# A change to a kernel

A Trainium2 kernel in raw Bass for eight cores. Each change is traced through the code before it is run; then its result is given, and at the end why.

## The inputs

From the reference program:

~~~python
kernel_name = 'mk_seq_preln_d2_jaxref_1024_c0d6e6'
~~~

The reference program's inputs, by name, type and shape, before any split over the cores:

~~~text
L0_attn_x: float32 [16, 2048, 1024]
L0_attn_W_dq: float32 [1024, 256]
L0_attn_W_uq: float32 [256, 1024]
L0_attn_W_dkv: float32 [1024, 256]
L0_attn_W_uk: float32 [256, 1024]
L0_attn_W_uv: float32 [256, 1024]
L0_attn_W_o: float32 [1024, 1024]
L0_ffn_gate_w: float32 [1024, 8]
L0_ffn_gate_b: float32 [8]
L0_ffn_expert_w: float32 [8, 1024, 1024]
L0_ffn_expert_b: float32 [8, 1024]
L1_attn_ln_gamma: float32 [1024]
L1_attn_ln_beta: float32 [1024]
L1_attn_W_qkv: float32 [3072, 1024]
L1_attn_b_qkv: float32 [3072]
L1_attn_W_out: float32 [1024, 1024]
L1_attn_b_out: float32 [1024]
L1_ffn_Wq: float32 [1024, 1024]
L1_ffn_Wk: float32 [1024, 1024]
L1_ffn_Wv: float32 [1024, 1024]
L1_ffn_Wo: float32 [1024, 1024]
L1_ffn_Ws1: float32 [1024, 256]
L1_ffn_bs1: float32 [256]
L1_ffn_Ws2: float32 [256, 1]
L1_ffn_bs2: float32 [1]
~~~

## The kernel

This version passes the check below. Parts that the changes do not touch are left out, as marked.

~~~python
import math
import numpy as np
import concourse.bass as bass
import concourse.mybir as mybir
from concourse.bass_utils import run_bass_kernel_spmd
F32 = mybir.dt.float32
BF16 = mybir.dt.bfloat16
AF = mybir.ActivationFunctionType
ALU = mybir.AluOpType
AX = mybir.AxisListType
S = 2048
DM = 1024
# ... lines 13 to 15 left out
NE = 8
GS = 16
NT = S // 128
EPS = 1e-5
# ... lines 20 to 63 left out
    for hp in range(8):
# ... lines 65 to 95 left out
P0, P1, P2, P3, P4, P5, P6, P_END = (0, 16384, 32768, 40960, 53248, 59392,
                                     63488, 67584)
WOUT_SPLIT = 6
LAG = 1
SUM_LAG = 3
class Ev:
    def __init__(self, sem, n, by=1, off=0):
        self.sem, self.n, self.by, self.off = sem, n, by, off
    def upto(self, seq, i):
        return (seq * self.n + self.off + i + 1) * self.by
class Eng:
# ... lines 107 to 110 left out
        self.order = nc.alloc_semaphore(name + "_order")
        self.n = 0
    def wait_ge(self, ev, seq, i):
        self._at_least(ev.sem, ev.upto(seq, i))
    def after(self, n):
        self._at_least(self.order, n)
# ... lines 117 to 123 left out
    def go(self, ins):
        if self.held is not None:
            ins._wait_ge(*self.held)
            self.held = None
        return ins
    def own(self, ins):
        self.go(ins).then_inc(self.order)
        self.n += 1
        return self.n
    def dma(self, dst, src, ev):
        if self.held is not None:
            self.e.wait_ge(*self.held)
            self.held = None
        self.e.dma_start(dst, src).then_inc(ev.sem, 16)
class Plan:
    def __init__(self, causal, mm_k, mm_v, run):
        self.slots = []
        for hp in range(8):
# ... lines 142 to 153 left out
        for i in full:
            kt = self.slots[i][2]
            if kt % run:
                self.adds[i] = len(self.adds)
            if kt % run == run - 1:
                self.sums_at[i + SUM_LAG].append((self.n_runs, i))
                for j in range(run):
                    self.run_of[i - j] = self.n_runs
# ... lines 162 to 169 stand in the diff
        def proj(hp):
            k = [(("k", hp, q), j, mm_k, 1.0)
# ... lines 172 to 174 left out
            if hp == 0:
                pair, t0, t1 = 0, 0, 16
            elif hp % 2 == 1:
                pair, t0, t1 = hp // 2 + 1, 0, 8 if hp < 7 else 0
            else:
                pair, t0, t1 = hp // 2, 8, 16
            v = [(("v", pair, t), j, 2 * mm_v, 0.5)
                 for t in range(t0, t1, 2) for j in range(2 * mm_v)]
            nk = [(("nk", hp, 0), j, 4, 0.25) for j in range(4)]
            nq = [(("nq", hp, 0), j, 4, 0.25) for j in range(4)]
            nb = [(("nb", hp, 0), j, 2, 1.0 - 0.75 * j) for j in range(2)]
            h = len(v) // 2
            return k + q[:2 * mm_k] + nk + q[2 * mm_k:] + v[:h] + nq + v[h:] + nb
        def take(units, into, i):
            u = units.pop(0)
            g, j, m, cost = u
            if j == 0:
                self.groups[g] = len(self.order)
                self.order.append(g)
            if g[0] == "nb" and j == 1:
# ... lines 195 to 222 stand in the diff
        self.n_groups = len(self.order)
class Core:
    def __init__(self, nc, n_seq):
# ... lines 226 to 233 left out
        self.bn = a("bn", [128, 4 * 12], F32).ap()
        self.mv = a("mv", [128, NT * 2], F32).ap()
        self.lnv = a("lnv", [128, NT * 2], F32).ap()
        self.rs = a("rs", [128, NT * 2], F32).ap()
        self.hs = a("hs", [128, NT * 2], F32).ap()
        self.cst = a("cst", [128, 8], F32).ap()
# ... lines 240 to 253 left out
        self.psb = self.ps.bitcast(BF16)
# ... lines 255 to 267 left out
        self.out_d = nc.dram_tensor("out", [n_seq, S, DM], F32,
                                    kind="ExternalOutput").ap()
        self.plan = (Plan(True, 2, 2, 2), Plan(False, 8, 8, 4))
        self.rows_d = nc.dram_tensor("row_sums", [2, 2, 512], F32).ap()
        self.events()
    def ev(self, name, n, by=1):
        return Ev(self.nc.alloc_semaphore(name), n, by)
    def two(self, name, n0, n1, by=1):
        sem = self.nc.alloc_semaphore(name)
        return Ev(sem, n0 + n1, by), Ev(sem, n0 + n1, by, n0)
    def events(self):
        ev, two = self.ev, self.two
# ... lines 280 to 282 left out
        self.d_blo = d("blo")
# ... lines 284 to 290 stand in the diff
        self.d_w1o = d("w1o")
# ... lines 292 to 297 left out
        p0, p1 = self.plan
        self.t_sc = two("scores", p0.n, p1.n)
        self.t_ex = two("exps", p0.n, p1.n)
        self.t_cx = two("contexts", p0.n, p1.n)
# ... lines 302 to 309 left out
        self.t_cn = two("ctx_scaled", 32, 32)
        self.t_fl = two("fill", p0.n_groups, p1.n_groups)
        self.t_fe = two("fill_out", p0.n_groups, p1.n_groups)
        self.t_sq = two("squares", 64, 64)
        self.t_m8 = two("norm_cols", 16, 16)
        self.t_gv = two("guard_sq", 8, 8)
# ... lines 316 to 322 stand in the diff
        self.c_be = ev("c_be", 1)
        self.c_g, self.c_gf = ev("c_gate", 16), ev("c_gate_read", 4)
        self.c_gl, self.c_ge = ev("c_logit", 4), ev("c_gexp", 4)
        self.c_w = ev("c_w", 4)
        self.c_w16, self.c_wt, self.c_wtv = ev("c_w16", 4), ev("c_wt", 4), ev("c_wtv", 4)
        self.c_x, self.c_xe = ev("c_expert", 256), ev("c_expert_add", 256)
# ... lines 329 to 335 stand in the diff
        self.f_gt, self.f_gtv = ev("f_gt", 2), ev("f_gtv", 2)
        self.f_h, self.f_ss = ev("f_h", 1), ev("f_ss", 1)
# ... lines 338 to 346 left out
    def pl(self, off, w, p0=0, p1=128):
        return self.pool[p0:p1, off:off + w]
    def plf(self, off, w, p0=0, p1=128):
        return self.poolf[p0:p1, off // 2:off // 2 + w]
# ... lines 351 to 354 left out
    def x(self, t, c0=0, w=DM):
        return self.xres[:, t * DM + c0:t * DM + c0 + w]
    @staticmethod
    def kbuf(hp):
        return P3 + (hp % 2) * 2048
# ... lines 360 to 365 stand in the diff
    def acc(self, L, r):
# ... lines 367 to 373 left out
    def sp_row_sums(self, sp, s, L):
        for g in range(32):
# ... lines 376 to 384 left out
            if g:
                sp.wait_ge(self.t_cn[L], s, g - 1)
# ... lines 387 to 423 left out
    def pool_bv(self, po, s, pair):
        p1 = self.plan[1]
        if pair >= 2:
            po.wait_ge(self.t_fe[1], s, p1.groups[("v", pair - 2, 14)])
        else:
            po.wait_ge(self.t_fe[1], s - 1, p1.groups[("v", pair + 2, 14)])
        h = (pair % 2) * 256
        po.dma(self.bvb[:, h:h + 256],
               self.d["b_l1v"][0][pair * 256:pair * 256 + 256]
               .partition_broadcast(128), self.d_bv[pair % 2])
    def pool_program(self, e):
        po = Eng(self.nc, e, "gpsimd")
        po.dma(self.auxb, self.d["aux_b"], self.d_auxb)
        p1 = self.plan[1]
        for s in range(self.n_seq):
            po.wait_ge(self.f_s, s - 1, 31)
# ... lines 440 to 459 stand in the diff
                    po.dma(self.pl(P4 + (hp % 2) * 2048, 2048),
                           self.d["w_l1qk"][hp + 2], self.d_wqk[hp % 2])
                if hp % 2 == 0 and hp < 6:
                    pair = hp // 2
                    po.wait_ge(self.t_fl[1], s, p1.groups[("v", pair, 14)])
                    po.dma(self.pl(P4 + 4096, 2048), self.d["w_l1v"][pair + 1],
                           self.d_wv)
                    self.pool_bv(po, s, pair + 1)
# ... lines 468 to 476 stand in the diff
            po.dma(self.pl(P1 + 14336, 2048), self.d["aux_e"], self.d_exm)
# ... lines 478 to 486 left out
    def transp8(self, pe, bank, src):
        for c in range(8):
            ins = pe.go(pe.e.matmul(self.bankb(bank, 128, c * 128),
                                    src[:, c * 128:c * 128 + 128], self.idb,
                                    start=True, stop=True, is_transpose=True))
        return ins
# ... lines 493 to 525 left out
    def pe_fill(self, pe, s, L, unit, wide=False):
        (kind, n, m), j, end = unit
# ... lines 528 to 530 left out
        if j == 0:
            if f >= 2:
                pe.wait_ge(self.t_fe[L], s, f - 2)
# ... lines 534 to 540 stand in the diff
                w = P1 + (10240 if kind == "k" else 8192)
                src = P1 + (4096 if kind == "k" else 0)
# ... lines 543 to 546 left out
                rhs = self.pl(src + j * 2048 + qb * 512, 512)
# ... lines 548 to 554 stand in the diff
            ins = self.pe_halves(pe, self.bank(b), lhsT, rhs, j == 0, end, wide)
        elif kind == "v":
            pair, t = n, m
            k = 2 if L == 0 else 8
            h, c = j // k, j % k
            if L == 0:
# ... lines 561 to 564 left out
                rhs = self.pl(P1 + 12288 + c * 1024 + pair * 256, 256)
# ... lines 566 to 571 stand in the diff
                                 c == 0, c == k - 1, wide)
        elif kind in ("nk", "nq"):
            pe.wait_ge(self.t_sq[L], s, 8 * n + 4 * (kind == "nq") + j)
            ins = pe.go(pe.e.matmul(
                self.bank(b, p0=32 * j, p1=32 * j + 32), self.ones[:, 0:32],
                self.pl(P6 + 2048 * (kind == "nq") + j * 512, 512),
                start=True, stop=True, tile_position=(0, 32 * j)))
        elif kind == "nb":
# ... lines 580 to 584 left out
        else:
            t, oh = n, m
            if j == 0:
                pe.wait_ge(self.d_w0o if L == 0 else self.d_w1o, s, 0)
                pe.wait_ge(self.t_cn[L], s, (WOUT_SPLIT - 1) * 4 + t // 4)
# ... lines 590 to 595 left out
    def pe_scores(self, pe, s, L, i):
        plan = self.plan[L]
        hp, qb, kt, nkt, r, c0 = plan.slots[i]
# ... lines 599 to 604 left out
        else:
            pe.wait_ge(self.c_xe, s, 255)
        pe.wait_ge(self.t_fe[L], s, plan.groups[("q", hp, 3)])
# ... lines 608 to 623 left out
    def pe_sums(self, pe, s, L, g, src, c0, start, stop):
        if start:
            if g:
                pe.wait_ge(self.t_zc[L], s, g - 1)
# ... lines 628 to 635 stand in the diff
                self.bank(5, w, c0, 64 * h, 64 * h + 64), self.ones[:, 0:64],
# ... lines 637 to 639 left out
    def pe_contexts(self, pe, s, L, i):
        plan = self.plan[L]
        hp, qb, kt, nkt, r, c0 = plan.slots[i]
# ... lines 643 to 657 stand in the diff
                self.bank(4, w, c0, 64 * h, 64 * h + 64),
                self.pl(self.vbuf(pair) + kt * 256 + (hp % 2) * 128 + h * 64, 64),
# ... lines 660 to 664 left out
        ins.then_inc(self.t_cx[L].sem)
    def pe_run_sums(self, pe, s, L, i):
        plan = self.plan[L]
        for r, j in plan.sums_at[i]:
            hp, qb, kt, nkt = plan.slots[j][0:4]
            pe.wait_ge(self.t_ad[L], s, plan.adds[j])
            self.pe_sums(pe, s, L, hp * 4 + qb, self.acc(L, r), 0,
                         kt == plan.run - 1, kt == nkt - 1
                         ).then_inc(self.t_sm[L].sem)
# ... lines 674 to 679 stand in the diff
            for u in plan.pre[i]:
                self.pe_fill(pe, s, L, u)
# ... lines 682 to 689 left out
            if begins:
                self.pe_contexts(pe, s, L, i - LAG)
        for i in range(plan.n + LAG, plan.n + 8):
# ... lines 693 to 700 stand in the diff
        def wo2(t):
            for oh in range(2):
                if t:
                    pe.wait_ge(self.c_woa, s, 2 * (t - 1) + oh)
                else:
                    pe.wait_ge(self.t_ex[0], s, p0.n - 1)
                pe.wait_ge(self.t_cn[0], s, 28 + t // 4)
# ... lines 708 to 713 left out
        def transposes(t):
            if t == 0:
                pe.wait_ge(self.t_fe[0], s, p0.n_groups - 1)
            else:
                pe.wait_ge(self.c_thv, s, t - 1)
            pe.wait_ge(self.c_hi, s, t)
            self.transp8(pe, 6, self.pl(P5 + (t % 2) * 1024, 1024)
                         ).then_inc(self.c_th.sem)
            if t:
                pe.wait_ge(self.c_tlv, s, t - 1)
            pe.wait_ge(self.c_lo, s, t)
            self.transp8(pe, 7, self.pl(P5 + 2048 + (t % 2) * 1024, 1024)
                         ).then_inc(self.c_tl.sem)
        def gate(t):
            b, j = 4 + (t // 4) % 2, t % 4
            if j == 0:
                if t >= 8:
                    pe.wait_ge(self.c_gf, s, t // 4 - 2)
                else:
                    pe.wait_ge(self.t_ce[0], s, 31)
            pe.wait_ge(self.s_gw, 0, 0)
            pe.wait_ge(self.c_tlv, s, t)
            pe.wait_ge(self.c_thv, s, t)
            for c in range(8):
                pe.go(pe.e.matmul(self.bank(b, 16, j * 16),
                                  self.pl(P1 + c * 2048 + t * 128, 128),
                                  self.gw[:, c * 16:c * 16 + 16],
                                  start=c == 0, stop=False))
            for c in range(8):
                ins = pe.go(pe.e.matmul(self.bank(b, 8, j * 16),
                                        self.pl(lot(t) + c * 128, 128),
                                        self.gw[:, c * 16:c * 16 + 8],
                                        start=False, stop=c == 7))
# ... lines 747 to 753 stand in the diff
                        pe.wait_ge(self.c_xe, s, i - 2)
                    else:
                        pe.wait_ge(self.t_ex[0], s, p0.n - 1)
                else:
                    b = i % 4
                    if i < 36:
                        pe.wait_ge(self.c_xe, s, 30 + i % 2)
# ... lines 761 to 772 stand in the diff
            bank = 4 + q % 2
            pe.wait_ge(self.c_gf, s, 2 + q % 2)
            pe.wait_ge(self.c_wtv, s, q - 2) if q >= 2 else None
# ... lines 776 to 782 left out
        def bias(t):
            for nh in range(2):
                if t:
                    pe.wait_ge(self.c_ba, s, 2 * (t - 1) + nh)
# ... lines 787 to 789 left out
                pe.wait_ge(self.c_be, s, 0)
                pe.wait_ge(self.c_wtv, s, t // 4)
                pe.go(pe.e.matmul(self.bank(6 + nh),
                                  self.pl(wt16 + t * 128, 128, 0, 16),
                                  self.pl(be16 + nh * 512, 512, 0, 16),
                                  start=True, stop=True)).then_inc(self.c_b.sem)
        lag = 8
# ... lines 797 to 826 stand in the diff
        gtb, qt, kt, vg = P5, P5 + 1024, P5 + 2048, P5 + 3072
        at, o2, sq = P1, P1 + 4096, P1 + 6144
        ctg, exm = P4 + 4096, P1 + 14336
        p1 = self.plan[1]
        for k in range(NT + 3):
            if k < NT:
                for oh in range(2):
                    if k:
                        pe.wait_ge(self.f_woa, s, 2 * (k - 1) + oh)
                    else:
                        pe.wait_ge(self.t_ex[1], s, p1.n - 1)
                    pe.wait_ge(self.s_brow, 0, 0)
                    pe.wait_ge(self.t_cn[1], s, 28 + k // 4)
# ... lines 840 to 952 left out
    def act_program(self, e):
        ac = Eng(self.nc, e, "scalar")
        ac.wait_ge(self.s_cst, 0, 1)
        for s in range(self.n_seq):
            self.act_pre(ac, s)
            self.act_attention(ac, s, 0)
# ... lines 959 to 964 stand in the diff
        ln = self.lnv.rearrange("p (w t) -> p w t", w=2)[:, which, 2 * g:2 * g + 2]
        rs = self.rs[:, which * NT + 2 * g:which * NT + 2 * g + 2]
        n = ac.own(ac.e.activation(ln.unsqueeze(2), var, AF.Ln,
                                   bias=self.cst[:, which:which + 1],
                                   scale=1.0 if which == 0 else float(1.0 + EPS)))
        ac.after(n)
        ins = ac.go(ac.e.activation(rs, ln, AF.Exp, bias=0.0, scale=-0.5))
        if out is not None:
            ins.then_inc(out.sem)
# ... lines 974 to 1006 left out
        ac.go(ac.e.activation(v, w, AF.Exp, bias=0.0, scale=0.5)
              ).then_inc(self.t_gr[L].sem)
    def act_attention(self, ac, s, L):
        plan = self.plan[L]
        self.act_guard(ac, s, L, 0)
        for i in range(plan.n):
# ... lines 1013 to 1016 left out
            at = self.pl(P5 + (i % 4) * 1024, 1024).rearrange(
                "p (h c) -> p h c", h=2)
            if i >= 4:
                ac.wait_ge(self.t_cx[L], s, i - 4)
# ... lines 1021 to 1025 left out
            ac.go(ac.e.activation(at[:, :, c0:512], src, AF.Exp,
                                  bias=self.negc[:, hp % 2:hp % 2 + 1],
                                  scale=1.0)).then_inc(self.t_ex[L].sem)
            if i in plan.guard_at:
                self.act_guard(ac, s, L, plan.guard_at[i])
    def act_experts(self, ac, s):
# ... lines 1032 to 1038 stand in the diff
                ac.go(ac.e.copy(
# ... lines 1040 to 1057 stand in the diff
                    self.gt[:, 32:64].rearrange("p (t n) -> p t n", n=8),
                    self.gt[:, 0:32].rearrange("p (t n) -> p t n", n=8),
                    AF.Exp, bias=0.0, scale=1.0)).then_inc(self.c_ge.sem)
        for q in range(4):
            ac.wait_ge(self.c_wt, s, q)
            b = 4 + q % 2
# ... lines 1064 to 1071 stand in the diff
                for c in range(8):
# ... lines 1073 to 1079 stand in the diff
                ins.then_inc(self.u_ev.sem)
            if g < 8:
# ... lines 1082 to 1084 left out
    def act_groups(self, ac, s):
        gt = self.gt
        qt, kt, vg = P5 + 1024, P5 + 2048, P5 + 3072
        at, rz, o2, sq = P1, P1 + 2048, P1 + 4096, P1 + 6144
# ... lines 1089 to 1092 left out
        ac.go(ac.e.activation(self.plf(sq, 128), self.bank(5, 128), AF.Exp,
                              bias=gt[:, 2:3], scale=1.0)).then_inc(self.f_pe.sem)
        ac.wait_ge(self.f_g, s, NT - 1)
        for i, (dst0, sc) in enumerate(((qt, 0.125), (kt, 1.0))):
            for hh in range(2):
                ac.wait_ge(self.f_qk, s, 2 * i + hh)
                ac.go(ac.e.activation(self.pl(dst0 + hh * 512, 512),
                                      self.bank(2 * i + hh), AF.Copy, bias=0.0,
                                      scale=sc)).then_inc(self.f_qkv.sem)
# ... lines 1102 to 1126 left out
        dv = Eng(self.nc, e, "vector")
# ... lines 1128 to 1157 left out
    def dve_stats(self, dv, g, out):
        for t in (2 * g, 2 * g + 1):
            b = self.bn[:, (t % 4) * 12:(t % 4) * 12 + 12]
            dv.own(dv.e.bn_stats(b[:, 0:6], self.x(t, 0, 512)))
            n = dv.own(dv.e.bn_stats(b[:, 6:12], self.x(t, 512, 512)))
            dv.after(n)
            ins = dv.go(dv.e.bn_aggr(self.mv[:, 2 * t:2 * t + 2], b))
        ins.then_inc(out.sem)
    def dve_apply(self, dv, t, dst, which, out):
        dv.go(dv.e.tensor_scalar(
            dst, self.x(t), self.mv[:, 2 * t:2 * t + 1],
            self.rs[:, which * NT + t:which * NT + t + 1],
            ALU.subtract, ALU.mult)).then_inc(out.sem)
# ... lines 1171 to 1181 left out
        p1 = self.plan[L]
# ... lines 1183 to 1198 left out
        (kind, n, m), j, end = unit
        plan = self.plan[L]
# ... lines 1201 to 1245 left out
        elif kind in ("nk", "nq"):
# ... lines 1247 to 1275 left out
        plan = self.plan[L]
        if i not in plan.adds:
            return
        hp, qb, kt = plan.slots[i][0:3]
# ... lines 1280 to 1298 left out
        plan = self.plan[L]
# ... lines 1300 to 1309 left out
    def dve_scale(self, dv, s, L, g):
        hp, qb = g // 4, g % 4
        qc = P0 if L == 0 else P1
        dv.wait_ge(self.t_ce[L], s, g)
        dv.wait_ge(self.d_rb[L], s, 2 * g + 1)
        dv.go(dv.e.tensor_tensor(
            self.pl(qc + hp * 2048 + qb * 512, 512), self.cc(L, g), self.wide(L),
            ALU.mult)).then_inc(self.t_cn[L].sem)
    def dve_attention(self, dv, s, L):
        plan = self.plan[L]
# ... lines 1320 to 1322 left out
        ends = {i: s[0] * 4 + s[1] for i, s in enumerate(plan.slots)
# ... lines 1324 to 1336 stand in the diff
                    self.dve_fill(dv, s, L, u)
# ... lines 1338 to 1340 left out
                self.dve_guard(dv, s, L, plan.guard_at[i - 1])
# ... lines 1342 to 1349 stand in the diff
        g = self.gt
        def wo2(t):
            for oh in range(2):
                dv.wait_ge(self.t_fe[0], s, p0.groups[("w", t, oh)])
                dv.wait_ge(self.c_wo, s, 2 * t + oh)
# ... lines 1355 to 1379 stand in the diff
            bh = self.pl(be16, 1024, 0, 16)
# ... lines 1381 to 1388 left out
            dv.go(dv.e.scalar_tensor_tensor(bh, bh, self.mhl[0:16, 0:1], blo,
                                            ALU.mult, ALU.add)
                  ).then_inc(self.c_be.sem)
        def gating(q):
# ... lines 1393 to 1429 left out
            dv.go(dv.e.tensor_tensor(w, l, bc(rw), ALU.mult)).then_inc(self.c_w.sem)
# ... lines 1431 to 1433 left out
            dv.go(dv.e.tensor_copy(w2[:, :, 0], w))
# ... lines 1435 to 1441 stand in the diff
                    dv.wait_ge(self.c_woa, s, 2 * t + nh)
# ... lines 1443 to 1449 stand in the diff
                    xs, self.bank(b), self.w32[:, t * 8 + ex:t * 8 + ex + 1], xs,
                    ALU.mult, ALU.add)).then_inc(self.c_xe.sem)
        def bias(t):
            for nh in range(2):
                dv.wait_ge(self.c_xe, s, 32 + 2 * t + nh)
                dv.wait_ge(self.c_b, s, 2 * t + nh)
                xs = self.x(t, nh * 512, 512)
                dv.go(dv.e.tensor_tensor(xs, xs, self.bank(6 + nh), ALU.add)
                      ).then_inc(self.c_ba.sem)
        lag = 8
# ... lines 1460 to 1466 stand in the diff
                    self.pl(P1, 16384).rearrange("p (c n) -> p c n", c=8)[
# ... lines 1468 to 1493 stand in the diff
            if t >= 4:
                dv.wait_ge(self.u_tr, s, t - 4)
            else:
                dv.wait_ge(self.c_tl, s, 15)
            self.dve_apply(dv, t, self.pl(P5 + (t % 4) * 1024, 1024), 1, self.u_x)
        hs = self.hs[:, 2 * g:2 * g + 2]
        hm = self.hs[:, NT + 2 * g:NT + 2 * g + 2]
        mean = self.mv.rearrange("p (t two) -> p t two", two=2)[
# ... lines 1502 to 1516 stand in the diff
        g32, gt32 = P6, P6 + 2048
        gtb, qt, kt = P5, P5 + 1024, P5 + 2048
        rz, o2, sq = P1 + 2048, P1 + 4096, P1 + 6144
        ctg = P4 + 4096
        for k in range(NT):
            for oh in range(2):
                dv.wait_ge(self.t_fe[1], s, p1.groups[("w", k, oh)])
                dv.wait_ge(self.f_wo, s, 2 * k + oh)
# ... lines 1525 to 1530 stand in the diff
            self.dve_stats(dv, k // 2, self.f_stat)
            dv.wait_ge(self.f_rs, s, k // 2)
            for t in (k - 1, k):
                if t >= 4:
                    dv.wait_ge(self.f_g, s, t - 4)
                else:
                    dv.wait_ge(self.t_cx[1], s, p1.n - 1)
                    dv.wait_ge(self.t_cn[1], s, 31)
                self.dve_apply(dv, t, self.plf(P5 + (t % 4) * 2048, 1024), 0,
                               self.f_x)
        dv.wait_ge(self.f_g, s, NT - 1)
        dv.go(dv.e.tensor_copy(self.plf(g32, 512), self.bank(0)))
        dv.go(dv.e.tensor_copy(self.plf(g32 + 1024, 512), self.bank(1))
# ... lines 1544 to 1663 left out
~~~

## The check

Each version is built for the chip and then run in the instruction-level simulator with its race detector on. The run must end, and the outputs must be finite and agree with the reference within bounds. A version can fail by a data race, a semaphore race, a deadlock, NaN or inf, wrong values, a read of memory that it has not written, or a refusal by the build. The simulator fills memory that was never written with NaN and refuses most reads of bytes that still belong to an earlier tile.

## Change 1, to the kernel above

~~~diff
--- before.py
+++ after.py
@@ -162,8 +162,6 @@
                 self.n_runs += 1
         self.groups = {}
         self.order = []
-        work = {hp: sum(512 - s[5] for s in self.slots if s[0] == hp)
-                for hp in range(8)}
         self.pre = [[] for _ in range(n + LAG)]
         self.post = [[] for _ in range(n + LAG)]
         self.guard_at = {}
@@ -195,28 +193,53 @@
                 self.guard_at[min(i + 3, self.last.get((g[1] - 1, 3), 0))] = g[1]
             into.append((g, j, j == m - 1))
             return cost
-        self.init = []
+        def group(kind, m):
+            return [u for u in first if u[0] == (kind, 0, m)]
         first = proj(0)
-        while first:
-            take(first, self.init, -9)
+        self.early, self.init = [], []
+        if causal:
+            order = [("k", q) for q in range(4)] + [("q", q) for q in range(4)]
+            order += [("nk", 0), ("nq", 0), ("v", 0), ("nb", 0), ("v", 2)]
+        else:
+            for q in range(3):
+                units, self_q = group("k", q), []
+                while units:
+                    take(units, self_q, -9)
+                self.early.append(self_q)
+            order = [("q", 0), ("q", 1), ("q", 2), ("v", 0), ("k", 3), ("q", 3),
+                     ("nk", 0), ("nq", 0), ("v", 2), ("nb", 0)]
+        for kind, m in order:
+            units = group(kind, m)
+            while units:
+                take(units, self.init, -9)
         del self.guard_at[-6]
+        for t in range(4, NT, 2):
+            units = group("v", t)
+            half = len(units) // 2
+            while units:
+                take(units, self.post[t - 4 + (len(units) <= half)], 0)
         wout = [(("w", t, oh), j, WOUT_SPLIT, 1.0) for t in range(NT)
                 for oh in range(2) for j in range(WOUT_SPLIT)]
-        at_hp, left = -1, []
+        at_hp, left, at = -1, [], 0
         for i in range(n):
             hp = self.slots[i][0]
             if hp != at_hp:
                 at_hp = hp
                 left = proj(hp + 1) if hp < 7 else wout
                 units = sum(u[3] for u in left) * (1.0 if hp < 7 else 0.75)
-                rate = units / (work[hp] - 6 * 512)
-                credit = 0.0
+                late = 12 if hp == 0 or (hp == 7 and not causal) else 0
+                at = i + late
+                rate = units / (sum(512 - s[5] for s in self.slots[at:]
+                                    if s[0] == hp) - 6 * 512)
             if i + 1 < n and self.slots[i + 1][0] != hp:
                 while left:
                     take(left, self.pre[i], i)
-            credit += rate * (512 - self.slots[i][5])
-            while credit > 0 and left:
-                credit -= take(left, self.post[i], i)
+            if i == at:
+                credit = 0.0
+            if i >= at:
+                credit += rate * (512 - self.slots[i][5])
+                while credit > 0 and left:
+                    credit -= take(left, self.post[i], i)
         self.flush = []
         while left:
             take(left, self.flush, n)
@@ -284,7 +307,7 @@
         self.d_x = [d(f"x{b}") for b in range(8)]
         self.d_out = [d(f"out{b}") for b in range(8)]
         self.d_w0a, self.d_w0b, self.d_w0o = d("w0a"), d("w0b"), d("w0o")
-        self.d_exp = (d("exp_even", 4), d("exp_odd", 4))
+        self.d_exp = [d(f"exp_{b}", 2) for b in range(4)]
         self.d_be = d("be", 2)
         self.d_wqk = (d("wqk_even", 4), d("wqk_odd", 4))
         self.d_wv, self.d_bv = d("wv", 4), (d("bv_even", 2), d("bv_odd", 2))
@@ -316,7 +339,7 @@
         self.t_gr = two("guard_root", 8, 8)
         self.t_ng = two("guard", 8, 8)
         self.c_wo, self.c_woa = ev("c_wo", 32), ev("c_woa", 32)
-        self.c_stat, self.c_rs = ev("c_stat", 8), ev("c_rs", 8)
+        self.c_stat = ev("c_stat", 16)
         self.c_x32, self.c_hi, self.c_lo = ev("c_x32", 16), ev("c_hi", 16), ev("c_lo", 16)
         self.c_th, self.c_thv = ev("c_th", 16), ev("c_thv", 16)
         self.c_tl, self.c_tlv = ev("c_tl", 16), ev("c_tlv", 16)
@@ -329,7 +352,7 @@
         self.c_b, self.c_ba = ev("c_bias", 32), ev("c_bias_add", 32)
         self.u_stat, self.u_rs = ev("u_stat", 8), ev("u_rs", 8)
         self.u_x, self.u_tr, self.u_ev = ev("u_x", 16), ev("u_tr", 16), ev("u_ev", 8)
-        self.u_res = ev("u_res", 16)
+        self.u_hs, self.u_res = ev("u_hs", 8), ev("u_res", 16)
         self.f_wo, self.f_woa = ev("f_wo", 32), ev("f_woa", 32)
         self.f_stat, self.f_rs = ev("f_stat", 8), ev("f_rs", 8)
         self.f_x, self.f_g, self.f_g32 = ev("f_x", 16), ev("f_groups", 16), ev("f_g32", 1)
@@ -360,6 +383,14 @@
     @staticmethod
     def vbuf(pair):
         return P3 + 4096 + (pair % 2) * 4096
+    EXPERT_AT = (P3, P2, P0, P0 + 8192, P0, P0 + 8192, P3 + 4096, P2)
+    EXPERT_BUF = (0, 1, 2, 3, 2, 3, 0, 1)
+    EXPERT_USE = (0, 0, 0, 0, 1, 1, 1, 1)
+    @staticmethod
+    def nth(ex, t, nh):
+        if ex < 6:
+            return ex * 32 + 2 * t + nh
+        return 192 + 4 * t + 2 * (ex - 6) + nh
     @staticmethod
     def temp(L):
         return P4 if L == 0 else P2
@@ -440,20 +471,24 @@
             po.dma(self.pl(P4, 4096), self.d["w_l0a"], self.d_w0a)
             po.dma(self.pl(P1 + 8192, 6144), self.d["w_l0b"], self.d_w0b)
             po.dma(self.pl(P2, 8192), self.d["w_l0o"], self.d_w0o)
-            for ex in range(NE):
+            for ex in (0, 1, 2, 3, 6, 7, 4, 5):
                 if ex == 0:
-                    po.wait_ge(self.t_cx[0], s, self.plan[0].n - 1)
-                elif ex == 1:
+                    po.wait_ge(self.t_cn[0], s, 31)
+                elif ex < 4:
                     po.wait_ge(self.c_wo, s, 31)
                 else:
-                    po.wait_ge(self.c_x, s, 32 * (ex - 1) - 1)
-                po.dma(self.pl(P3 if ex % 2 == 0 else P2, 8192),
-                       self.d["w_exp"][ex], self.d_exp[ex % 2])
-            po.wait_ge(self.c_x, s, 255)
-            po.dma(self.pl(P4, 2048), self.d["w_l1qk"][0], self.d_wqk[0])
-            po.dma(self.pl(P4 + 4096, 2048), self.d["w_l1v"][0], self.d_wv)
-            po.dma(self.pl(P4 + 2048, 2048), self.d["w_l1qk"][1], self.d_wqk[1])
-            self.pool_bv(po, s, 0)
+                    po.wait_ge(self.c_be, s, 0)
+                    po.wait_ge(self.c_x, s, self.nth(ex - 6 if ex > 5 else ex - 2,
+                                                     15, 1))
+                po.dma(self.pl(self.EXPERT_AT[ex], 8192), self.d["w_exp"][ex],
+                       self.d_exp[self.EXPERT_BUF[ex]])
+                if ex == 7:
+                    po.wait_ge(self.c_b, s, 31)
+                    po.dma(self.pl(P4, 2048), self.d["w_l1qk"][0], self.d_wqk[0])
+                    po.dma(self.pl(P4 + 4096, 2048), self.d["w_l1v"][0], self.d_wv)
+                    po.dma(self.pl(P4 + 2048, 2048), self.d["w_l1qk"][1],
+                           self.d_wqk[1])
+                    self.pool_bv(po, s, 0)
             for hp in range(8):
                 if hp < 6:
                     po.wait_ge(self.t_fl[1], s, p1.groups[("q", hp, 3)])
@@ -468,9 +503,8 @@
             po.wait_ge(self.t_fl[1], s, p1.groups[("nb", 7, 0)])
             po.dma(self.pl(P0, 8192), self.d["w_l1o"], self.d_w1o)
             po.dma(self.pl(P0 + 8192, 8192), self.d["w_fq"], self.d_fq)
-            po.wait_ge(self.t_cx[1], s, p1.n - 1)
+            po.wait_ge(self.t_cn[1], s, 31)
             po.dma(self.pl(P3, 8192), self.d["w_fv"], self.d_fv)
-            po.wait_ge(self.t_cn[1], s, 31)
             po.dma(self.pl(P2, 8192), self.d["w_fk"], self.d_fk)
             po.wait_ge(self.f_wo, s, 31)
             po.dma(self.pl(P0, 8192), self.d["w_fo"], self.d_fo)
@@ -534,7 +568,7 @@
             elif L == 0:
                 pe.wait_ge(self.a_tev, s, 15)
             else:
-                pe.wait_ge(self.u_ev, s, 7)
+                pe.wait_ge(self.c_ba, s, 31)
         if kind in "kq":
             hp, qb = n, m
             if L == 0:
@@ -548,7 +582,7 @@
             else:
                 if j == 0:
                     pe.wait_ge(self.d_wqk[hp % 2], s, hp // 2)
-                    pe.wait_ge(self.u_ev, s, 7)
+                    pe.wait_ge(self.u_ev, s, 2 * qb + 1)
                 lhsT = self.pl(P4 + (hp % 2) * 2048
                                + (1024 if kind == "k" else 0) + j * 128, 128)
                 rhs = self.pl(P0 + j * 2048 + qb * 512, 512)
@@ -566,6 +600,7 @@
             else:
                 if j == 0:
                     pe.wait_ge(self.d_wv, s, pair)
+                    pe.wait_ge(self.u_ev, s, t // 2)
                 lhsT = self.pl(P0 + c * 2048 + (t + h) * 128, 128)
                 rhs = self.pl(P4 + 4096 + c * 256, 256)
             ins = self.pe_halves(pe, self.bank(b, 256, 256 * h), lhsT, rhs,
@@ -628,8 +663,7 @@
             elif L == 0:
                 pe.wait_ge(self.f_add, s - 1, 31)
             else:
-                pe.wait_ge(self.c_gf, s, 3)
-                pe.wait_ge(self.c_wtv, s, 3)
+                pe.wait_ge(self.u_ev, s, 7)
         w = 512 - c0
         for h in range(2):
             ins = pe.go(pe.e.matmul(
@@ -643,15 +677,14 @@
         at = P5 + (i % 4) * 1024
         w = 512 - c0
         pair, g = hp // 2, hp * 4 + qb
-        pe.wait_ge(self.t_fe[L], s, plan.groups[("v", pair, 14)])
+        pe.wait_ge(self.t_fe[L], s, plan.groups[("v", pair, kt - kt % 2)])
         if kt == 0:
             if g:
                 pe.wait_ge(self.t_ce[L], s, g - 1)
             elif L == 0:
                 pe.wait_ge(self.f_add, s - 1, 31)
             else:
-                pe.wait_ge(self.c_gf, s, 3)
-                pe.wait_ge(self.c_wtv, s, 3)
+                pe.wait_ge(self.u_ev, s, 7)
         pe.wait_ge(self.t_ex[L], s, i)
         for h in range(2):
             ins = pe.go(pe.e.matmul(
@@ -674,6 +707,8 @@
     def pe_attention(self, pe, s, L):
         plan = self.plan[L]
         for u in plan.init:
+            if L == 1 and u[0:2] == (("k", 0, 3), 0):
+                self.pe_l1_transposes(pe, s, 7)
             self.pe_fill(pe, s, L, u, True)
         self.pe_scores(pe, s, L, 0)
         for i in range(plan.n + LAG):
@@ -693,8 +728,18 @@
             self.pe_run_sums(pe, s, L, i)
         for u in plan.flush:
             self.pe_fill(pe, s, L, u, True)
+    def pe_l1_transposes(self, pe, s, h):
+        for j in range(2):
+            t = 2 * h + j
+            if h:
+                pe.wait_ge(self.u_ev, s, h - 1)
+            else:
+                pe.wait_ge(self.c_gf, s, 3)
+                pe.wait_ge(self.c_wtv, s, 3)
+            pe.wait_ge(self.u_x, s, t)
+            self.transp8(pe, 4 + j, self.pl(P5 + (t % 4) * 1024, 1024)
+                         ).then_inc(self.u_tr.sem)
     def pe_experts(self, pe, s):
-        ew = lambda ex: P3 if ex % 2 == 0 else P2
         lot = lambda t: P4 + (t % 2) * 1024
         be16, wt16 = P4 + 2048, P4 + 3072
         p0 = self.plan[0]
@@ -747,7 +792,7 @@
             ins.then_inc(self.c_g.sem)
         def expert(ex, t):
             for nh in range(2):
-                i = ex * 32 + t * 2 + nh
+                i = self.nth(ex, t, nh)
                 if ex == 0:
                     b = i % 2
                     if i >= 2:
@@ -761,12 +806,12 @@
                         pe.wait_ge(self.c_woa, s, 31)
                     else:
                         pe.wait_ge(self.c_xe, s, i - 4)
-                pe.wait_ge(self.d_exp[ex % 2], s, ex // 2)
+                pe.wait_ge(self.d_exp[self.EXPERT_BUF[ex]], s, self.EXPERT_USE[ex])
                 pe.wait_ge(self.c_thv, s, t)
                 for c in range(8):
                     ins = pe.go(pe.e.matmul(
                         self.bank(b), self.pl(P1 + c * 2048 + t * 128, 128),
-                        self.pl(ew(ex) + c * 1024 + nh * 512, 512),
+                        self.pl(self.EXPERT_AT[ex] + c * 1024 + nh * 512, 512),
                         start=c == 0, stop=c == 7))
                 ins.then_inc(self.c_x.sem)
         def weights_t(q):
@@ -797,30 +842,27 @@
         for k in range(NT + lag):
             if k < NT:
                 wo2(k)
-            if 0 <= k - 2 < NT:
-                transposes(k - 2)
             if 0 <= k - 3 < NT:
-                gate(k - 3)
+                transposes(k - 3)
+            if 0 <= k - 4 < NT:
+                gate(k - 4)
             if k >= lag:
                 expert(0, k - lag)
         for q in range(4):
             weights_t(q)
-        for ex in range(1, NE - 1):
+        for ex in range(1, 6):
             for t in range(NT):
                 expert(ex, t)
                 if ex == 1:
                     bias(t)
-        for k in range(NT + 6):
-            if k < NT:
-                expert(NE - 1, k)
-            h = (k - 1) // 2 - 2
-            if k % 2 == 1 and 0 <= h < 8:
-                for j in range(2):
-                    t = 2 * h + j
-                    pe.wait_ge(self.u_ev, s, h - 1) if h else pe.wait_ge(self.c_ba, s, 31)
-                    pe.wait_ge(self.u_x, s, t)
-                    self.transp8(pe, 6 + j, self.pl(P5 + (t % 4) * 1024, 1024)
-                                 ).then_inc(self.u_tr.sem)
+        for t in range(NT):
+            expert(6, t)
+            expert(7, t)
+            if t % 2 == 1 and t > 1:
+                self.pe_l1_transposes(pe, s, (t - 1) // 2 - 1)
+            if t in (6, 10, 14):
+                for u in self.plan[1].early[(t - 6) // 4]:
+                    self.pe_fill(pe, s, 1, u, True)
     def pe_groups(self, pe, s):
         fq, fk, fv, fo = P0 + 8192, P2, P3, P0
         g32, gt32 = P6, P6 + 2048
@@ -959,6 +1001,28 @@
             self.act_experts(ac, s)
             self.act_attention(ac, s, 1)
             self.act_groups(ac, s)
+    def act_tile_norm(self, ac, s, t):
+        ln, rs = self.lnv[:, t:t + 1], self.rs[:, t:t + 1]
+        x32 = self.plf(P6 + (t % 2) * 2048, 1024)
+        ac.wait_ge(self.c_stat, s, t)
+        n = ac.own(ac.e.activation(ln, self.mv[:, 2 * t + 1:2 * t + 2], AF.Ln,
+                                   bias=self.cst[:, 0:1], scale=1.0))
+        ac.after(n)
+        n = ac.own(ac.e.activation(rs, ln, AF.Exp, bias=0.0, scale=-0.5))
+        ac.after(n)
+        n = ac.own(ac.e.activation(self.hs[:, NT + t:NT + t + 1],
+                                   self.hs[:, t:t + 1], AF.Identity, bias=0.0,
+                                   scale=rs))
+        ac.after(n)
+        ac.wait_ge(self.c_lo, s, t - 2) if t >= 2 else ac.wait_ge(
+            self.t_cx[0], s, self.plan[0].n - 1)
+        ac.go(ac.e.activation(x32, self.x(t), AF.Identity,
+                              bias=self.hs[:, NT + t:NT + t + 1], scale=rs)
+              ).then_inc(self.c_x32.sem)
+        ac.wait_ge(self.c_th, s, t - 2) if t >= 2 else None
+        ac.wait_ge(self.c_x32, s, t)
+        ac.go(ac.e.copy(self.pl(P5 + (t % 2) * 1024, 1024), x32)
+              ).then_inc(self.c_hi.sem)
     def act_rstd(self, ac, g, which, out):
         var = self.mv.rearrange("p (t two) -> p t two", two=2)[
             :, 2 * g:2 * g + 2, 1:2]
@@ -1032,7 +1096,9 @@
         lot = lambda t: P4 + (t % 2) * 1024
         wt16 = P4 + 3072
         for k in range(NT + 8):
-            t = k - 2
+            if 1 <= k <= NT:
+                self.act_tile_norm(ac, s, k - 1)
+            t = k - 3
             if 0 <= t < NT:
                 ac.wait_ge(self.c_g, s, t - 2) if t >= 2 else None
                 ac.wait_ge(self.c_tl, s, t)
@@ -1040,18 +1106,7 @@
                     self.pl(lot(t), 1024).rearrange("p (c n) -> p c n", c=8),
                     self.bankb(7).rearrange("p (c n) -> p c n", c=8))
                     ).then_inc(self.c_tlv.sem)
-            if k < NT and k % 2 == 1:
-                g = k // 2
-                ac.wait_ge(self.c_stat, s, g)
-                self.act_rstd(ac, g, 0, self.c_rs)
-                for t in (2 * g, 2 * g + 1):
-                    ac.wait_ge(self.c_th, s, t - 2) if t >= 2 else ac.wait_ge(
-                        self.t_cx[0], s, self.plan[0].n - 1)
-                    ac.wait_ge(self.c_x32, s, t)
-                    ac.go(ac.e.copy(self.pl(P5 + (t % 2) * 1024, 1024),
-                                    self.plf(P6 + (t % 2) * 2048, 1024))
-                          ).then_inc(self.c_hi.sem)
-            kg = k - 3
+            kg = k - 4
             if 0 <= kg < NT and kg % 4 == 3:
                 ac.wait_ge(self.c_gl, s, kg // 4)
                 ac.go(ac.e.activation(
@@ -1064,8 +1119,8 @@
             ac.go(ac.e.copy(self.pl(wt16 + q * 512, 512, 0, 16),
                             self.psb[0:16, b * 1024:b * 1024 + 512])
                   ).then_inc(self.c_wtv.sem)
-        for g in range(8 + 3):
-            h = g - 2
+        for g in range(8 + 1):
+            h = g - 1
             if 0 <= h < 8:
                 ac.wait_ge(self.d_vl1, 0, 0)
                 ac.wait_ge(self.u_tr, s, 2 * h + 1)
@@ -1073,7 +1128,7 @@
                     ins = ac.go(ac.e.activation(
                         self.pl(P0 + c * 2048 + h * 256, 256).rearrange(
                             "p (j n) -> p j n", j=2),
-                        self.psb[:, 6 * 1024:8 * 1024].rearrange(
+                        self.psb[:, 4 * 1024:6 * 1024].rearrange(
                             "p (j n) -> p j n", j=2)[:, :, c * 128:c * 128 + 128],
                         AF.Identity, bias=self.vl1[:, 8 + c:9 + c],
                         scale=self.vl1[:, c:c + 1]))
@@ -1324,13 +1379,18 @@
                 if plan.last[s[0:2]] == i}
         rows_lag = LAG if L == 0 else SUM_LAG
         for i in range(plan.n + 16):
+            if i == plan.n + LAG:
+                for u in plan.flush:
+                    self.dve_fill(dv, s, L, u)
+            if L == 1 and i % 24 == 20 and i // 24 < NT:
+                self.dve_residual(dv, s, i // 24)
             if i - LAG in ends:
                 self.dve_copy_sums(dv, s, L, ends[i - LAG], i - LAG)
             if i - rows_lag in ends:
                 self.dve_copy_rows(dv, s, L, ends[i - rows_lag], i - rows_lag)
             if i - rows_lag - 3 in ends:
                 self.dve_reciprocal(dv, s, L, ends[i - rows_lag - 3])
-            if i - rows_lag - 9 in ends:
+            if i - rows_lag - 9 in ends and ends[i - rows_lag - 9] < 31:
                 self.dve_scale(dv, s, L, ends[i - rows_lag - 9])
             if i < plan.n + LAG:
                 for u in plan.pre[i]:
@@ -1342,8 +1402,6 @@
             if i < plan.n + LAG:
                 for u in plan.post[i]:
                     self.dve_fill(dv, s, L, u)
-        for u in plan.flush:
-            self.dve_fill(dv, s, L, u)
     def dve_experts(self, dv, s):
         p0 = self.plan[0]
         be16 = P4 + 2048
@@ -1355,25 +1413,25 @@
                 xs = self.x(t, oh * 512, 512)
                 dv.go(dv.e.tensor_tensor(xs, xs, self.bank(2 + oh), ALU.add)
                       ).then_inc(self.c_woa.sem)
-        def norm(k):
-            dv.wait_ge(self.c_woa, s, 4 * k + 3)
-            self.dve_stats(dv, k, self.c_stat)
-            dv.wait_ge(self.c_rs, s, k)
-            for t in (2 * k, 2 * k + 1):
-                x32 = self.plf(P6 + (t % 2) * 2048, 1024)
-                if t >= 2:
-                    dv.wait_ge(self.c_hi, s, t - 2)
-                    dv.wait_ge(self.c_lo, s, t - 2)
-                else:
-                    dv.wait_ge(self.t_cn[0], s, 31)
-                self.dve_apply(dv, t, x32, 0, self.c_x32)
-                dv.wait_ge(self.c_tl, s, t - 2) if t >= 2 else None
-                dv.wait_ge(self.c_x32, s, t)
-                dv.wait_ge(self.c_hi, s, t)
-                dv.go(dv.e.tensor_tensor(
-                    self.pl(P5 + 2048 + (t % 2) * 1024, 1024), x32,
-                    self.pl(P5 + (t % 2) * 1024, 1024), ALU.subtract)
-                    ).then_inc(self.c_lo.sem)
+        def stats(t):
+            b = self.bn[:, (t % 4) * 12:(t % 4) * 12 + 12]
+            dv.wait_ge(self.c_woa, s, 2 * t + 1)
+            dv.own(dv.e.bn_stats(b[:, 0:6], self.x(t, 0, 512)))
+            n = dv.own(dv.e.bn_stats(b[:, 6:12], self.x(t, 512, 512)))
+            dv.after(n)
+            n = dv.own(dv.e.bn_aggr(self.mv[:, 2 * t:2 * t + 2], b))
+            dv.after(n)
+            dv.go(dv.e.tensor_scalar(self.hs[:, t:t + 1],
+                                     self.mv[:, 2 * t:2 * t + 1], -1.0, None,
+                                     ALU.mult)).then_inc(self.c_stat.sem)
+        def low(t):
+            dv.wait_ge(self.c_tl, s, t - 2) if t >= 2 else None
+            dv.wait_ge(self.c_hi, s, t)
+            dv.go(dv.e.tensor_tensor(
+                self.pl(P5 + 2048 + (t % 2) * 1024, 1024),
+                self.plf(P6 + (t % 2) * 2048, 1024),
+                self.pl(P5 + (t % 2) * 1024, 1024), ALU.subtract)
+                ).then_inc(self.c_lo.sem)
         def bias_rows():
             braw = self.plf(P3 + 8192, 1024, 0, 16)
             blo = self.plf(P3 + 10240, 1024, 0, 16)
@@ -1435,7 +1493,7 @@
             dv.go(dv.e.tensor_copy(w2[:, :, 1], w)).then_inc(self.c_w16.sem)
         def expert(ex, t):
             for nh in range(2):
-                i = ex * 32 + t * 2 + nh
+                i = self.nth(ex, t, nh)
                 b = i % 2 if ex == 0 else i % 4
                 if ex == 0:
                     dv.wait_ge(self.c_w, s, t // 4)
@@ -1443,7 +1501,7 @@
                 elif ex == 2:
                     dv.wait_ge(self.c_ba, s, 2 * t + nh)
                 else:
-                    dv.wait_ge(self.c_xe, s, i - 32)
+                    dv.wait_ge(self.c_xe, s, self.nth(ex - 1, t, nh))
                 dv.wait_ge(self.c_x, s, i)
                 xs = self.x(t, nh * 512, 512)
                 dv.go(dv.e.scalar_tensor_tensor(
@@ -1460,7 +1518,12 @@
         for k in range(NT + lag):
             if k < NT:
                 wo2(k)
-            t = k - 2
+                stats(k)
+            if k == 2:
+                self.dve_scale(dv, s, 0, 31)
+            if 0 <= k - 2 < NT:
+                low(k - 2)
+            t = k - 3
             if 0 <= t < NT:
                 dv.wait_ge(self.c_th, s, t)
                 dv.go(dv.e.tensor_copy(
@@ -1468,26 +1531,27 @@
                         :, :, t * 128:t * 128 + 128],
                     self.bankb(6).rearrange("p (c n) -> p c n", c=8))
                     ).then_inc(self.c_thv.sem)
-            if k < NT and k % 2 == 1:
-                norm(k // 2)
-            if k == 2:
+            if k == 3:
                 bias_rows()
-            if k >= 3 and k - 3 < NT and (k - 3) % 4 == 3:
-                gating((k - 3) // 4)
+            if k >= 4 and k - 4 < NT and (k - 4) % 4 == 3:
+                gating((k - 4) // 4)
             if k >= lag:
                 expert(0, k - lag)
-        for ex in range(1, NE - 1):
+        for ex in range(1, 6):
             for t in range(NT):
                 expert(ex, t)
                 if ex == 1:
                     bias(t)
-        for k in range(NT + 6):
-            if k < NT:
-                expert(NE - 1, k)
-            if k % 2 == 1 and k < NT:
-                self.dve_l1_norm(dv, s, (k - 1) // 2)
+        for t in range(NT):
+            expert(6, t)
+            if t in (7, 11, 15):
+                for u in self.plan[1].early[(t - 7) // 4]:
+                    self.dve_fill(dv, s, 1, u)
+            expert(7, t)
+            if t % 2 == 1:
+                self.dve_l1_norm(dv, s, (t - 1) // 2)
     def dve_l1_norm(self, dv, s, g):
-        dv.wait_ge(self.c_xe, s, 224 + 4 * g + 3)
+        dv.wait_ge(self.c_xe, s, self.nth(7, 2 * g + 1, 1))
         self.dve_stats(dv, g, self.u_stat)
         dv.wait_ge(self.u_rs, s, g)
         for t in (2 * g, 2 * g + 1):
@@ -1502,15 +1566,15 @@
             :, 2 * g:2 * g + 2, 0:1]
         rs = self.rs[:, 2 * g:2 * g + 2]
         dv.own(dv.e.tensor_scalar(hs, rs, 1.0, None, ALU.add))
-        n = dv.own(dv.e.tensor_tensor(hm.unsqueeze(2), mean, rs.unsqueeze(2),
-                                      ALU.mult))
-        dv.after(n)
-        for t in (2 * g, 2 * g + 1):
-            dv.wait_ge(self.u_x, s, t)
-            dv.go(dv.e.tensor_scalar(
-                self.x(t), self.x(t), self.hs[:, t:t + 1],
-                self.hs[:, NT + t:NT + t + 1], ALU.mult, ALU.subtract)
-                ).then_inc(self.u_res.sem)
+        dv.go(dv.e.tensor_tensor(hm.unsqueeze(2), mean, rs.unsqueeze(2),
+                                 ALU.mult)).then_inc(self.u_hs.sem)
+    def dve_residual(self, dv, s, t):
+        dv.wait_ge(self.u_hs, s, t // 2)
+        dv.wait_ge(self.u_x, s, t)
+        dv.go(dv.e.tensor_scalar(
+            self.x(t), self.x(t), self.hs[:, t:t + 1],
+            self.hs[:, NT + t:NT + t + 1], ALU.mult, ALU.subtract)
+            ).then_inc(self.u_res.sem)
     def dve_groups(self, dv, s):
         gt = self.gt
         p1 = self.plan[1]
@@ -1525,6 +1589,8 @@
                 xs = self.x(k, oh * 512, 512)
                 dv.go(dv.e.tensor_tensor(xs, xs, self.bank(2 + oh), ALU.add)
                       ).then_inc(self.f_woa.sem)
+            if k == 2:
+                self.dve_scale(dv, s, 1, 31)
             if k % 2 == 0:
                 continue
             dv.wait_ge(self.f_woa, s, 2 * k + 1)
~~~

### Trace

1. Hunks in order.
 - Plan: `work` goes. `early`, an explicit `init` order and v groups spread over `post` arrive, and `late = 12` delays the fill rate.
 - Events: `d_exp` becomes four semaphores, `c_stat` counts 16, `c_rs` goes, `u_hs` is new.
 - `EXPERT_AT`, `EXPERT_BUF`, `EXPERT_USE`, `nth`: expert weights in P3, P2, P0, P0+8192, P3+4096.
 - Pool: expert order 0,1,2,3,6,7,4,5, layer-1 weights loaded after expert 7, and P3 loads wait on `t_cn`.
 - PE: finer `u_ev` waits, bank 4/5 guards, per-tile v wait, `pe_l1_transposes` in banks 4 and 5, and experts 6 and 7 interleaved.
 - ACT: `act_tile_norm` replaces the norm part; the layer-1 copy reads banks 4 and 5.
 - DVE attention: flush moved into the loop, `dve_residual` woven in, and scale skipped for group 31.
 - DVE experts: `stats`, `low`, scale 31 at `k == 2`; early fills.
 - `dve_l1_norm` and `dve_residual` are split; `dve_groups` gets scale 31 at `k == 2`.

2. Expert numbering. `nth(5,15,1)` is 191, `nth(6,0,0)` 192, `nth(7,0,0)` 194, `nth(6,1,0)` 196, `nth(7,15,1)` 255. PE and DVE both issue 6 then 7 for each t, so `c_x` and `c_xe` rise in that order. For expert 6 the DVE waits on `nth(5,t,nh)`; for expert 7 on `nth(6,t,nh)`, two earlier. The bank index `i % 4` with `c_xe` at i - 4 still holds. The count is consistent.

3. Expert buffers. Is any buffer overwritten while being read? Expert 6 goes to 45056..53248, which overlaps expert 0 (40960..49152) and `braw` at P3+8192. Its load waits on `c_be` and on `nth(0,15,1)` = 31. Expert 7 waits on 63 for P2, expert 4 on 95 for P0, expert 5 on 127 for P0+8192. Experts 1, 2 and 3 wait on `c_wo` 31, after the PE's last read of P0 and P2 in wo2. Each `d_exp` semaphore has two uses, the second issued only after PE consumed the first, so its increments cannot mix. These lines close it.

4. Layer-1 weights at P4. They overwrite `lot`, `be16` and `wt16`. The pool waits on `c_b` 31, the last bias matmul, which PE issues after every gate. The Trainium skill states that matmuls start and complete in program order, so the `lot` reads are finished too.

5. Layer-0 tile norm on ACT. For tile 0, `act_tile_norm(0)` waits on `c_stat` 0 (DVE at k = 0) and on `t_cx` at n - 1. The removed `norm` held the x32 write at P6 behind `dv.wait_ge(self.t_cn[0], s, 31)`; ACT does not. Whether `wide(0)` or `cc(0,31)` touches P6 lies in lines left out, so no race can be stated there. The rest of the handshake runs: `c_x32`, then `c_hi`, then `low(0)` at k = 2, then the PE's transposes at k = 3.

6. Scale 31 in layer 0. The attention loop now has `and ends[i - rows_lag - 9] < 31`, and g = 31 is hp 7, qb 3, so its scale is not issued there. In `dve_experts` it is issued at k = 2, after wo2 for tiles 0, 1 and 2. Does anything before that need it? The PE's `wo2(t)` waits on `t_cn[0]` at 28 + t // 4, so tiles 0 to 2 need only 28, and 31 is first needed at t = 12. The pool's expert 0 load waits on `t_cn[0]` 31, and DVE first needs that expert at k = 8. DVE's own old wait on 31 went with `norm`. No cycle in layer 0.

7. Scale 31 in layer 1. The same condition holds for L = 1, since `dve_attention` has one loop for both layers. `t_cn[1]` is the second half of `two("ctx_scaled", 32, 32)`, so at s = 0 `upto(0, 31)` is 0 + 32 + 31 + 1 = 64. After layer-1 attention the semaphore has 32 + 31 = 63. The only printed increment of it is in `dve_scale`.

8. Running `dve_groups` by hand.
 - k = 0: two wo additions, waits on `f_wo` 0 and 1. PE needs `t_cn[1]` at 28 only, which is reached. `k == 2` is false, `k % 2 == 0` continues.
 - k = 1: two additions, again with PE waiting on 28. `k == 2` is false. DVE passes `f_woa` 3, runs `dve_stats(dv, 0, ...)` and waits on `f_rs` 0, which ACT is to supply.
 - Then `for t in (k - 1, k)` begins with t = 0. `t >= 4` is false, so the code takes `dv.wait_ge(self.t_cx[1], s, p1.n - 1)` and `dv.wait_ge(self.t_cn[1], s, 31)`.
 - That wait needs 64 while the semaphore holds 63. The missing increment comes from `self.dve_scale(dv, s, 1, 31)` at k = 2, later in the same DVE program.

9. Could something else free it? The two `t < 4` waits are printed in the kernel and the diff leaves them as they are; only the `if k == 2` lines enter that loop. No other engine increments `t_cn`. DVE's queue is in order: the Trainium skill's PSUM page says VectorE queues are strict FIFO, so the k = 2 scale cannot overtake the wait. `_at_least` is left out, but 64 was not satisfied by any earlier DVE wait, so having seen a smaller value does not cover it. DVE stays there for good; the pool stops at `po.wait_ge(self.t_cn[1], s, 31)` and PE at tile 12 or sooner.

10. Remaining places, briefly. In the interleaved experts, PE transposes pair h at t = 2h + 3, after DVE's `dve_l1_norm(h)` at t = 2h + 1; `u_ev` h - 1 precedes by one pair. The early k groups 0, 1 and 2 at t = 6, 10, 14 need `u_ev` 1, 3 and 5, given by pairs issued by t = 5, 9, 13. Pair 7 is transposed before group k 3. `dve_residual` covers t = 0 to 15 at i = 20 to 380; whether plan 1 is that long follows from 8 × 4 × 16 = 512 slots if none is masked, which `causal` False suggests.

11. Weighing. Step 5 leaves a possible race that hidden lines decide. Step 8 is certain on every schedule: DVE waits on an increment that only its own later instruction makes. The forecast is a hang in the final group stage.

Verdict before the run: it deadlocks (chance of passing: 3 in 100).

### Result

The version failed with a data race.

~~~text
RaceCondition: Single-core race (core 0)
READ(pool) without proper synchronization with prior op WRITE(pool) which is DVE instruction #1123, but this READ is only synchronized with DVE instructions through #1122.
Prior Instruction I-31064 : DVE TensorTensor wait:S[fill_out]>=160 out=[dt.bfloat16@pool_set+65024:[[67584, 128], [1, 512]]] in=[dt.bfloat16@pool_set+42496:[[67584, 128], [1, 512]], dt.bfloat16@pool_set+42496:[[67584, 128], [1, 512]]] op=AluOpType.mult  update:S[squares]++1
Current Instruction I-7836 :  PE Matmult wait:S[squares]>=68 out=[dt.float32@ps_set+396800:[[4096, 32], [1, 512]]] in=[dt.bfloat16@pool_set+65024:[[67584, 128], [1, 512]], dt.bfloat16@auxb_set+128:[[576, 128], [1, 32]]] start_tensor_calc=True stop_tensor_calc=True tile_size=(128, 32) tile_position=(0, 96)  update:S[fill]++1
~~~

## Trying a fix

The read is the matmul of unit j = 3 of ("nk", 0, 0) in layer 1: 65024 is P6 + 3 * 512, and squares 68 is 64 + 3 + 1. The prior write reads 42496 = P3 + 1536, key block 3, and waits for fill_out 160 = 152 + 8: ("k", 0, 3) is now the eighth group. The wait assumes the squares come as k0 to k3, then q0 to q3. The new `early` and `order` give k0, k1, k2, q0, q1, q2, k3, q3, so 68 is q0's square, while k3's is 71. The wait must follow the plan's own order; a recorded index keeps the early fills. The nq waits were merely late. Steps 7 to 9 also hold: `dve_groups` waits for `t_cn[1]` 31 at k = 1 before its scale at k = 2. That scale moves to k = 1, ahead of the wait.

~~~diff
--- before.py
+++ after.py
@@ -162,4 +162,5 @@
                 self.n_runs += 1
         self.groups = {}
+        self.squares = {}
         self.order = []
         self.pre = [[] for _ in range(n + LAG)]
@@ -189,4 +190,6 @@
             if j == 0:
                 self.groups[g] = len(self.order)
+                if g[0] in ("k", "q"):
+                    self.squares[g] = len(self.squares)
                 self.order.append(g)
             if g[0] == "nb" and j == 1:
@@ -607,5 +610,5 @@
                                  c == 0, c == k - 1, wide)
         elif kind in ("nk", "nq"):
-            pe.wait_ge(self.t_sq[L], s, 8 * n + 4 * (kind == "nq") + j)
+            pe.wait_ge(self.t_sq[L], s, self.plan[L].squares[(kind[1], n, j)])
             ins = pe.go(pe.e.matmul(
                 self.bank(b, p0=32 * j, p1=32 * j + 32), self.ones[:, 0:32],
@@ -1590,5 +1593,5 @@
                 dv.go(dv.e.tensor_tensor(xs, xs, self.bank(2 + oh), ALU.add)
                       ).then_inc(self.f_woa.sem)
-            if k == 2:
+            if k == 1:
                 self.dve_scale(dv, s, 1, 31)
             if k % 2 == 0:
~~~

Each norm matmul now waits for exactly the square it reads; all eight squares of head pair 0 are issued before nk, so no cycle arises, and later pairs keep their old counts. The scale at k = 1 needs only copies, reciprocal and row DMAs begun in attention, and the PE needs only count 28 there. The remaining risk is the rest of layer 1, which the first run did not reach, with waits in left-out lines that may assume the old group order. Chance of passing: 66 in 100.

The patched version passed the check.

The pass confirms the recorded index and the earlier scale together; no run tested either alone, and the patched version was not run on a chip. The patch cures the race and gives up one tile of the delay that the change gave the layer-1 scale. "The nq waits were merely late" is false for j = 3: its index 7 is exactly q3's place, so only j = 0 to 2 waited late.

## Why change 1 failed

The rule comes from the kernel's own counting: a count names an event only while the events come in the order that the index formula assumes. Before the change `proj` put all k groups of a head pair before its q groups, which protected the formula.

The second fault's rule is that an in-order queue must issue an increment before it waits for it. Before the change the attention loop issued the scale of group 31, ahead of `dve_groups`.

The first fault can give wrong values on a chip: the Trainium skill says engines synchronize only through semaphores, so PE may read stale P6. No version was run on a chip.

The trace in hindsight. Step 10 passed the reordered k groups, 0 to 3, after checking `u_ev` alone ("Pair 7 is transposed before group k 3"), and no step visited the `nk` wait. It was assumed that reordering groups leaves the counts on other semaphores valid. The printed order of the new groups beside `8 * n + 4 * (kind == "nq") + j` was enough to show the slip.

Step 11 ranked the layer-1 hang first; the race lies earlier, in layer 1's initial fills, and ended the run before the hang could show. The hang follows from printed lines, as steps 7 to 9 argue, but no run showed it by itself. The patched version moves the scale ahead of the wait, so it lacks the fault.

The possible race of step 5 was left open over left-out lines. The patched version leaves those lines of layer 0 alone, and its run reported no race.

To carry over. When a change reorders the work that increments a counting semaphore, recompute every wait index written as a closed formula, including those in lines the diff leaves alone.
